# A change to a kernel

A Trainium2 kernel in Tile. Each change is traced through the code before it is run; then its result is given, and at the end why.

## The inputs

From the reference program:

~~~python
kernel_name = 'mk_xattn_ffn_d1_seqx_r2_6088c4'
~~~

The reference program's inputs, by name, type and shape:

~~~text
x: float32 [2, 2048, 512]
ctx_1024: float32 [2, 128, 512]
mask_Bx1xSxS2_fk0: float32 [2, 1, 2048, 128]
L0_xattn_wq_w: float32 [512, 512]
L0_xattn_wq_b: float32 [512]
L0_xattn_wk_w: float32 [512, 512]
L0_xattn_wk_b: float32 [512]
L0_xattn_wv_w: float32 [512, 512]
L0_xattn_wv_b: float32 [512]
L0_xattn_wo_w: float32 [512, 512]
L0_xattn_wo_b: float32 [512]
L0_ffn_w_freq_real: float32 [512, 512]
L0_ffn_w_freq_imag: float32 [512, 512]
L0_ffn_bias: float32 [512]
~~~

## The kernel

This version passes the check below.

~~~python
import math
from contextlib import ExitStack
import concourse.bass as bass
import concourse.tile as tile
from concourse import mybir
from concourse.masks import make_identity
from concourse._compat import with_exitstack
FP = mybir.dt.float32
AF = mybir.ActivationFunctionType
ALU = mybir.AluOpType
AX = mybir.AxisListType
P = 128
LN_EPS = 1e-5
MASKED = -1e9
UNIT = -MASKED
@with_exitstack
def kernel_body(
    ctx: ExitStack,
    tc: tile.TileContext,
    x: bass.AP,
    enc: bass.AP,
    mask: bass.AP,
    wq_w: bass.AP,
    wq_b: bass.AP,
    wk_w: bass.AP,
    wk_b: bass.AP,
    wv_w: bass.AP,
    wv_b: bass.AP,
    wo_w: bass.AP,
    wo_b: bass.AP,
    wf_re: bass.AP,
    wf_im: bass.AP,
    ffn_b: bass.AP,
    dft_cos: bass.AP,
    dft_sin: bass.AP,
    out: bass.AP,
):
    nc = tc.nc
    B, S, D = x.shape
    K = enc.shape[1]
    DH = 32
    H = D // DH
    NC = D // P
    NR = P // DH
    HH = H // 2
    TG = 4
    GQ = TG * P
    assert K == P and S % GQ == 0 and NC == 4 and NR == 4
    SCALE = 1.0 / math.sqrt(DH)
    const = ctx.enter_context(tc.tile_pool(name="const", bufs=1))
    big = ctx.enter_context(tc.tile_pool(name="big", bufs=1))
    work = ctx.enter_context(tc.tile_pool(name="work", bufs=2))
    small = ctx.enter_context(tc.tile_pool(name="small", bufs=4))
    ps_sc = ctx.enter_context(
        tc.tile_pool(name="ps_sc", bufs=2, space=bass.MemoryType.PSUM)
    )
    ps_tp = ctx.enter_context(
        tc.tile_pool(name="ps_tp", bufs=2, space=bass.MemoryType.PSUM)
    )
    ps_mm = ctx.enter_context(
        tc.tile_pool(name="ps_mm", bufs=2, space=bass.MemoryType.PSUM)
    )
    HD = D // 2
    HC = NC // 2
    def big_tile(tag, bufs, name):
        return big.tile([P, NC, D], FP, tag=tag, bufs=bufs, name=name)
    def chunks(rows):
        return rows.rearrange("(c p) n -> p c n", p=P)
    def const_tile(shape, name):
        return const.tile(shape, FP, tag=name, name=name)
    ident = const_tile([P, P], "ident")
    make_identity(nc, ident)
    ctx.enter_context(tc.manual_schedule())
    flip = const_tile([P, P], "flip")
    nc.vector.tensor_copy(flip, ident[:, P - 1 :: -1])
    power = const_tile([P, TG], "power")
    nc.vector.memset(power, -0.5)
    ngroups = B * S // GQ
    last = ngroups - 1
    def place(i):
        return divmod(i * GQ, S)
    rows, groups, masks = {}, {}, {}
    def load_rows(i):
        b, q0 = place(i)
        rows[i] = []
        for t in range(TG):
            xt = work.tile([P, D], FP, tag="rows", bufs=TG, name=f"rows_{i}_{t}")
            nc.sync.dma_start(xt, x[b, q0 + t * P : q0 + (t + 1) * P, :])
            rows[i].append(xt)
    def load_residual(i):
        b, q0 = place(i)
        xs = groups[i] = big_tile("x", 2, f"x_{i}")
        for t in range(TG):
            nc.sync.dma_start(xs[:, t, :], x[b, q0 + t * P : q0 + (t + 1) * P, :])
    def load_mask(i):
        b, q0 = place(i)
        mt = masks[i] = work.tile([P, TG, K], FP, tag="mask", name=f"mask_{i}")
        nc.sync.dma_start(
            mt, mask[b, 0, q0 : q0 + GQ, :].rearrange("(t p) k -> p t k", p=P)
        )
    bk = const_tile([P, NC], "bk")
    bq = const_tile([P, NC], "bq")
    wk = big_tile("qT", 2, "wk")
    wv = big_tile("qT", 2, "wv")
    wq = const_tile([P, NC, D], "wq")
    nc.scalar.dma_start(wk[:, :HC, :], chunks(wk_w[:HD, :]))
    enc_sb = []
    for b in range(B):
        e = work.tile([P, D], FP, tag="norm", bufs=3, name=f"enc_{b}")
        nc.sync.dma_start(e, enc[b])
        enc_sb.append(e)
    nc.sync.dma_start(wk[:, HC:, :], chunks(wk_w[HD:, :]))
    nc.scalar.dma_start(bk, wk_b.rearrange("(c p) -> p c", p=P))
    nc.scalar.dma_start(bq, wq_b.rearrange("(c p) -> p c", p=P))
    nc.scalar.dma_start(wq, chunks(wq_w))
    load_rows(0)
    load_mask(0)
    load_rows(1)
    nc.sync.dma_start(wv, chunks(wv_w))
    bv = const_tile([P, D], "bv")
    nc.sync.dma_start(bv, wv_b.partition_broadcast(P))
    wr = big_tile("x", 2, "wr")
    wi = big_tile("x", 2, "wi")
    row0 = const_tile([1, 2, D], "row0")
    nc.sync.dma_start(row0[:, 0, :], wf_re[0:1, :])
    nc.sync.dma_start(row0[:, 1, :], wf_im[0:1, :])
    nc.sync.dma_start(wr[:, :HC, :], chunks(wf_re[1 : HD + 1, :]))
    nc.sync.dma_start(wr[:, HC:, :], chunks(wf_re[HD:, :]))
    nc.sync.dma_start(wi[:, :HC, :], chunks(wf_im[1 : HD + 1, :]))
    nc.sync.dma_start(wi[:, HC:, :], chunks(wf_im[HD:, :]))
    dft = big_tile("pt", 6, "dft")
    nc.sync.dma_start(dft[:, :HC, :], chunks(dft_cos[HD:, :]))
    nc.sync.dma_start(dft[:, HC:, :], chunks(dft_sin[HD:, :]))
    wo = const_tile([P, NC, D], "wo")
    nc.sync.dma_start(wo, chunks(wo_w))
    bo = const_tile([P, D], "bo")
    nc.sync.dma_start(bo, wo_b.partition_broadcast(P))
    bf = const_tile([P, D], "bf")
    nc.sync.dma_start(bf, ffn_b.partition_broadcast(P))
    def transpose_rows(dst, src, name, eng):
        ps = ps_tp.tile([P, NC, P], FP, tag="tp", name=f"tp_{name}")
        for c in range(NC):
            nc.tensor.transpose(ps[:, c, :], src[:, c * P : (c + 1) * P], ident)
        if eng is nc.scalar:
            nc.scalar.copy(dst, ps)
        else:
            eng.tensor_copy(dst, ps)
    def chain(name, lhs, rhs, width=D):
        ps = ps_mm.tile([P, D], FP, tag="mm", name=name)
        for c in range(NC):
            nc.tensor.matmul(
                ps[:, :width], lhs(c), rhs(c), start=(c == 0), stop=(c == NC - 1)
            )
        return ps[:, :width]
    def statistics(xt, mv, name):
        st = small.tile([P, 6], FP, tag="st", name=f"st_{name}")
        nc.vector.bn_stats(st, xt)
        nc.vector.bn_aggr(mv, st)
    def inverse_deviations(rstd, var):
        nc.gpsimd.tensor_scalar(rstd, var, LN_EPS, None, ALU.add)
        nc.gpsimd.tensor_tensor(rstd, rstd, power[:, : rstd.shape[1]], ALU.pow)
    def normalize(dst, src, mv, rstd):
        nc.vector.tensor_scalar(
            dst, src, mv[:, 0:1], rstd, ALU.subtract, ALU.mult
        )
    rels, stats, xnTs, qTs = {}, {}, {}, {}
    def relative(i, t, eng):
        xt = rows[i][t]
        d = work.tile([P, D], FP, tag="rel", bufs=4, name=f"rel_{i}_{t}")
        eng.tensor_scalar(d, xt, xt[:, 0:1], None, ALU.subtract)
        rels.setdefault(i, []).append(d)
    def query_statistics(i, first, end):
        if first == 0:
            mv = small.tile([P, TG, 2], FP, tag="mv", name=f"mv_{i}")
            rstd = small.tile([P, TG], FP, tag="rstd", name=f"rstd_{i}")
            stats[i] = mv, rstd
        mv, rstd = stats[i]
        for t in range(first, end):
            statistics(rels[i][t], mv[:, t, :], f"a{i}_{t}")
        if i == 0:
            inverse_deviations(rstd[:, first:end], mv[:, first:end, 1])
        elif end == TG:
            inverse_deviations(rstd, mv[:, :, 1])
    def query_norm(i, t):
        mv, rstd = stats[i]
        normalize(rels[i][t], rels[i][t], mv[:, t, :], rstd[:, t : t + 1])
    def query_transposes(i, t):
        if t == 0:
            xnTs[i] = big_tile("xnT", 1, f"xnT_{i}")
        transpose_rows(
            xnTs[i][:, :, t * P : (t + 1) * P], rels[i][t], f"a{i}_{t}", nc.scalar
        )
    class Queries:
        def __init__(self, i, g):
            self.i, self.g = i, g
        def pe(self):
            i, g = self.i, self.g
            if g == 0:
                qTs[i] = big_tile("qT", 2, f"qT_{i}")
            self.ps = chain(
                f"q_{i}_{g}",
                lambda c: wq[:, c, g * P : (g + 1) * P],
                lambda c: xnTs[i][:, c, :],
            )
        def evict(self):
            nc.scalar.activation(
                qTs[self.i][:, self.g, :],
                self.ps,
                AF.Identity,
                bias=bq[:, self.g : self.g + 1],
            )
        on_vector = False
    weights = {}
    def scores(i, t):
        b = place(i)[0]
        sc = [
            ps_sc.tile([P, 2, NC, K], FP, tag="sc", name=f"sc_{i}_{t}_{hf}")
            for hf in range(2)
        ]
        for g in range(NC):
            for r in range(NR):
                rows = slice(r * DH, (r + 1) * DH)
                nc.tensor.matmul(
                    sc[r // 2][:, r % 2, g, :],
                    qTs[i][rows, g, t * P : (t + 1) * P],
                    kT[rows, g, b * K : (b + 1) * K],
                    start=True,
                    stop=True,
                )
        return sc
    class Softmax:
        def __init__(self, i, t, hf, sc):
            self.n = f"{i}_{t}_{hf}"
            self.sc = sc
            self.mrow = masks[i][:, t, :].unsqueeze(1).to_broadcast([P, HH, K])
        def masked(self):
            self.w = work.tile([P, HH, K], FP, tag="w", bufs=5, name=f"w_{self.n}")
            nc.vector.tensor_tensor(
                self.w, self.sc.rearrange("p r g k -> p (r g) k"), self.mrow, ALU.mult
            )
        def maxima(self):
            w = self.w
            nc.vector.scalar_tensor_tensor(w, w, 0.0, w, ALU.is_equal, ALU.subtract)
            self.nmax = small.tile([P, HH], FP, tag="nmax", name=f"nmax_{self.n}")
            nc.vector.tensor_reduce(self.nmax, w, AX.X, ALU.min)
            nc.vector.tensor_scalar(self.nmax, self.nmax, UNIT, None, ALU.mult)
        def exponentials(self):
            w = self.w
            self.den = small.tile([P, HH], FP, tag="den", name=f"den_{self.n}")
            for h in range(HH):
                nc.scalar.activation(
                    w[:, h, :],
                    w[:, h, :],
                    AF.Exp,
                    bias=self.nmax[:, h : h + 1],
                    scale=-UNIT,
                    accum_out=self.den[:, h : h + 1],
                )
        def divided(self):
            w = self.w
            rden = small.tile([P, HH], FP, tag="rden", name=f"rden_{self.n}")
            nc.vector.reciprocal(rden, self.den)
            nc.gpsimd.tensor_tensor(
                w, w, rden.unsqueeze(2).to_broadcast([P, HH, K]), ALU.mult
            )
    pts = {}
    def transposed_weights(i, t, first, end):
        if t == 0 and first == 0:
            pts[i] = [big_tile("pt", 6, f"pt_{i}_{g}") for g in range(NC)]
        ws = weights[i, t]
        for g in range(first, end):
            ps = ps_tp.tile([P, NR, P], FP, tag="tp", name=f"tpw_{i}_{t}_{g}")
            for r in range(NR):
                nc.tensor.transpose(
                    ps[:, r, :], ws[r // 2].w[:, (r % 2) * NC + g, :], ident
                )
            nc.scalar.copy(pts[i][g][:, :, t * P : (t + 1) * P], ps)
    cTs = {}
    def context(i, first, end):
        b = place(i)[0]
        if first == 0:
            cTs[i] = big_tile("cT", 1, f"cT_{i}")
        cT = cTs[i]
        for g in range(first, end):
            ps = ps_mm.tile([P, GQ], FP, tag="mm", name=f"c_{i}_{g}")
            for r in range(NR):
                h = g * NR + r
                nc.tensor.matmul(
                    ps[r * DH : (r + 1) * DH, :],
                    v[:, b, h * DH : (h + 1) * DH],
                    pts[i][g][:, r, :],
                    start=True,
                    stop=True,
                )
            nc.scalar.copy(cT[:, g, :], ps)
    def output_bias(i):
        xs = groups[i]
        for t in range(TG):
            nc.gpsimd.tensor_tensor(xs[:, t, :], xs[:, t, :], bo, ALU.add)
    fstats = {}
    class Project:
        def __init__(self, i, t):
            self.i, self.t = i, t
        def pe(self):
            i, t = self.i, self.t
            self.ps = chain(
                f"o_{i}_{t}",
                lambda c: cTs[i][:, c, t * P : (t + 1) * P],
                lambda c: wo[:, c, :],
            )
        def evict(self):
            xt = groups[self.i][:, self.t, :]
            nc.vector.tensor_tensor(xt, self.ps, xt, ALU.add)
        on_vector = True
    def ffn_statistics(i, t):
        n = f"f{i}_{t}"
        mv = small.tile([P, 2], FP, tag="mvf", name=f"mv_{n}")
        rstd = small.tile([P, 1], FP, tag="rstdf", name=f"rstd_{n}")
        statistics(groups[i][:, t, :], mv, n)
        inverse_deviations(rstd, mv[:, 1:2])
        fstats[i, t] = mv, rstd
    norms, nTs = {}, {}
    def ffn_norm(i, t):
        xt = groups[i][:, t, :]
        mv, rstd = fstats.pop((i, t))
        n = work.tile([P, D], FP, tag="norm", bufs=3, name=f"norm_f{i}_{t}")
        normalize(n, xt, mv, rstd)
        nc.gpsimd.tensor_tensor(xt, xt, bf, ALU.add)
        norms[i, t] = n
    def ffn_transposes(i, t):
        nTs[i, t] = work.tile([P, NC, P], FP, tag="nT", name=f"nT_{i}_{t}")
        transpose_rows(nTs[i, t], norms.pop((i, t)), f"f{i}_{t}", nc.scalar)
    class Ffn:
        def __init__(self, i, t):
            self.i, self.t = i, t
        def pe(self):
            nT = nTs.pop((self.i, self.t))
            self.ps = chain(
                f"y_{self.i}_{self.t}",
                lambda c: nT[:, c, :],
                lambda c: m_ffn[:, c, :],
            )
        def evict(self):
            b, q0 = place(self.i)
            xt = groups[self.i][:, self.t, :]
            nc.vector.tensor_tensor(xt, self.ps, xt, ALU.add)
            nc.sync.dma_start(
                out[b, q0 + self.t * P : q0 + (self.t + 1) * P, :], xt
            )
        on_vector = True
    encT = work.tile([P, NC, B * K], FP, tag="w", bufs=5, name="encT")
    kT = const_tile([P, NC, B * K], "kT")
    v = const_tile([P, B, D], "v")
    def keys():
        nc.scalar.mul(bk, bk, SCALE / UNIT)
        for b in range(B):
            transpose_rows(
                encT[:, :, b * K : (b + 1) * K], enc_sb[b], f"enc_{b}", nc.vector
            )
        for g in range(NC):
            ps = chain(
                f"k_{g}",
                lambda c: wk[:, c, g * P : (g + 1) * P],
                lambda c: encT[:, c, :],
                B * K,
            )
            nc.scalar.activation(
                kT[:, g, :], ps, AF.Identity, bias=bk[:, g : g + 1], scale=SCALE / UNIT
            )
    class Values:
        def __init__(self, b):
            self.b = b
        def pe(self):
            self.ps = chain(
                f"v_{self.b}",
                lambda c: encT[:, c, self.b * K : (self.b + 1) * K],
                lambda c: wv[:, c, :],
            )
        def evict(self):
            nc.vector.tensor_tensor(v[:, self.b, :], self.ps, bv, ALU.add)
        on_vector = True
    m_ffn = const_tile([P, NC, D], "m_ffn")
    half = big_tile("pt", 6, "half")
    cols = big.tile([P, 4, HC, HD], FP, tag="cT", bufs=1, name="cols")
    class FoldRows:
        def __init__(self, name, t, other, sign, c):
            self.name, self.t, self.other, self.sign = name, t, other, sign
            self.c = c
        def pe(self):
            t, c = self.t, self.c
            self.low = ps_mm.tile([P, D], FP, tag="mm", name=f"low_{self.name}_{c}")
            nc.tensor.matmul(
                self.low, flip, t[:, HC - 1 - c, :], start=True, stop=True
            )
        def evict(self):
            t, c = self.t, self.c
            total, high = t[:, HC - 1 - c, :], t[:, HC + c, :]
            nc.vector.tensor_tensor(total, self.low, high, ALU.add)
            if c == 0:
                nc.vector.tensor_copy(total[0:1, :], high[0:1, :])
            nc.vector.tensor_tensor(high, high, self.low, ALU.subtract)
            if c == 0:
                nc.vector.tensor_scalar(
                    high[0:1, :], row0[:, self.other, :], self.sign, None, ALU.mult
                )
        on_vector = True
    def fold_columns():
        up, down = slice(HD + 1, D), slice(HD - 1, 0, -1)
        rp, rm, ip, im = wr[:, :HC, :], wr[:, HC:, :], wi[:, :HC, :], wi[:, HC:, :]
        for k, (x1, x2, op, first) in enumerate(
            (
                (rp[:, :, up], rp[:, :, down], ALU.add, rp[:, :, HD : HD + 1]),
                (im[:, :, up], im[:, :, down], ALU.add, im[:, :, HD : HD + 1]),
                (ip[:, :, down], ip[:, :, up], ALU.subtract, rp[:, :, 0:1]),
                (rm[:, :, up], rm[:, :, down], ALU.subtract, im[:, :, 0:1]),
            )
        ):
            nc.vector.tensor_tensor(cols[:, k, :, 1:], x1, x2, op)
            nc.vector.tensor_copy(cols[:, k, :, 0:1], first)
    class Half:
        def __init__(self, what, g):
            self.what, self.g = what, g
        def pe(self):
            what, g = self.what, self.g
            self.ps = chain(
                f"half_{what}_{g}",
                lambda i: cols[
                    :,
                    2 * what + i // HC,
                    HC - 1 - i if i < HC else i - HC,
                    g * P : (g + 1) * P,
                ],
                lambda i: dft[:, i, :],
            )
        def evict(self):
            nc.scalar.copy(half[:, self.what * HC + self.g, :], self.ps)
        on_vector = False
    class FfnMatrix:
        def __init__(self, g):
            self.g = g
        def pe(self):
            g = self.g
            self.ps = chain(
                f"m_{g}",
                lambda i: half[:, i, g * P : (g + 1) * P],
                lambda i: dft[:, i, :],
            )
        def evict(self):
            nc.scalar.mul(m_ffn[:, self.g, :], self.ps, 1.0 / D)
        on_vector = False
    carried = []
    def run(job):
        job.pe()
        job.evict()
    def call(work):
        for f, *args in work:
            f(*args)
    def slot(i, t, chains, turned=None, early=(), pool=(), on_a=(), on_b=(), on_c=(), end=()):
        first, second, third = chains
        sc = scores(i, t)
        halves = weights[i, t] = [Softmax(i, t, hf, sc[hf]) for hf in range(2)]
        halves[0].masked()
        while carried:
            carried.pop(0).evict()
        call(pool)
        call(early)
        halves[0].maxima()
        def start(job):
            if job:
                job.pe()
                if not job.on_vector:
                    job.evict()
        def finish(job):
            if job and job.on_vector:
                job.evict()
        start(first)
        if turned:
            transposed_weights(*turned, 0, NC // 2)
        halves[0].exponentials()
        halves[1].masked()
        finish(first)
        call(on_a)
        halves[1].maxima()
        start(second)
        if turned:
            transposed_weights(*turned, NC // 2, NC)
        halves[1].exponentials()
        halves[0].divided()
        finish(second)
        call(on_b)
        if third:
            third.pe()
            if end:
                third.evict()
            else:
                carried.append(third)
        call(end)
        halves[1].divided()
        call(on_c)
    keys()
    for t in range(TG):
        relative(0, t, nc.vector)
        query_statistics(0, t, t + 1)
        if t > 0:
            query_norm(0, t - 1)
    query_norm(0, TG - 1)
    for t in range(TG):
        query_transposes(0, t)
        relative(1, t, nc.gpsimd)
    query_statistics(1, 0, TG)
    for t in range(TG):
        query_norm(1, t)
    folds = [
        FoldRows(name, w, other, sign, c)
        for name, w, other, sign in (("wr", wr, 1, -1.0), ("wi", wi, 0, 1.0))
        for c in range(HC)
    ]
    for g in range(NC):
        run(Queries(0, g))
        if g > 0:
            run(folds[g - 1])
    halves_of = [Half(what, g) for what in range(2) for g in range(HC)]
    m = [FfnMatrix(g) for g in range(NC)]
    none = [None] * TG
    for i in range(ngroups):
        p, pp, n, nn = i - 1, i - 2, i + 1, i + 2
        has_n, has_nn = n <= last, nn <= last
        q = [Queries(n, g) for g in range(NC)] if has_n else none
        q_nn = Queries(nn, 0) if has_nn else None
        o = [Project(p, t) for t in range(TG)] if p >= 0 else none
        f_pp = [Ffn(pp, t) for t in range(TG)] if pp >= 0 else none
        f_p = Ffn(p, 0) if p >= 0 else None
        if i == 0:
            first, second = [Values(0), Values(1), q[0]], [q[1], q[2], q[3]]
            third, fourth = halves_of[:3], [halves_of[3], m[0], q_nn]
        else:
            if i == 1:
                first, second = [m[1], m[2], q[1]], [q[2], q[3], m[3]]
            else:
                first, second = [f_pp[1], f_pp[2], q[1]], [q[2], q[3], f_pp[3]]
            third, fourth = o[:3], [o[3], f_p, q_nn]
            if not has_n:
                first, second = [f_pp[1], f_pp[2], None], [f_pp[3], o[0], None]
                third, fourth = [o[1], o[2], None], [o[3], f_p, None]
        def ahead(*work):
            return list(work) if has_nn else []
        def behind(*work):
            return list(work) if p >= 0 else []
        def before(*work):
            return list(work) if pp >= 0 else []
        call(ahead((load_rows, nn)))
        if has_n:
            load_mask(n)
        call(before((load_residual, p)))
        slot(
            i,
            0,
            first,
            turned=(p, TG - 1) if p >= 0 else None,
            early=(
                [(query_transposes, n, t) for t in range(TG)]
                if i == 0
                else before((ffn_transposes, pp, 1), (ffn_transposes, pp, 2))
            ),
            pool=ahead(*[(relative, nn, t, nc.gpsimd) for t in range(TG)]),
            on_b=before((ffn_norm, pp, 3)) + ahead((query_statistics, nn, 0, 2)),
            on_c=ahead((query_statistics, nn, 2, TG)),
            end=(
                [(run, folds[3])] if i == 0 else [(context, p, 0, 2 if has_n else NC)]
            ),
        )
        slot(
            i,
            1,
            second,
            turned=(i, 0),
            early=(behind((context, p, 2, NC)) if has_n else [])
            + before((ffn_transposes, pp, 3)),
            pool=behind((output_bias, p)) if p > 0 else [],
            on_b=([(fold_columns,)] if i == 0 else [])
            + ahead((query_norm, nn, 0), (query_norm, nn, 1)),
        )
        if i == 0:
            load_residual(0)
            nc.vector.memset(dft[0:1, HC, :], 1.0)
        slot(
            i,
            2,
            third,
            turned=(i, 1),
            early=ahead((query_transposes, nn, 0), (query_transposes, nn, 1)),
            pool=behind((output_bias, p)) if p == 0 else [],
            on_b=behind((ffn_statistics, p, 0))
            + ahead((query_norm, nn, 2), (query_norm, nn, 3))
            + behind((ffn_norm, p, 0)),
            on_c=behind((ffn_statistics, p, 1)),
        )
        if i == last:
            load_residual(last)
        slot(
            i,
            3,
            fourth,
            turned=(i, 2),
            early=ahead((query_transposes, nn, 2), (query_transposes, nn, 3))
            + behind((ffn_transposes, p, 0)),
            on_a=behind((ffn_statistics, p, 2)),
            on_b=behind((ffn_statistics, p, 3), (ffn_norm, p, 1)),
            on_c=behind((ffn_norm, p, 2)),
        )
    while carried:
        carried.pop(0).evict()
    p = last - 1
    f = [Ffn(p, t) for t in range(TG)]
    ffn_transposes(p, 1)
    ffn_transposes(p, 2)
    run(f[1])
    ffn_norm(p, 3)
    run(f[2])
    ffn_transposes(p, 3)
    output_bias(last)
    run(f[3])
    transposed_weights(last, TG - 1, 0, NC)
    context(last, 0, NC)
    o = [Project(last, t) for t in range(TG)]
    f = [Ffn(last, t) for t in range(TG)]
    for t in range(TG):
        run(o[t])
        ffn_statistics(last, t)
        ffn_norm(last, t)
        if t >= 2:
            ffn_transposes(last, t - 2)
    for t in range(TG):
        run(f[t])
        if t + 2 < TG:
            ffn_transposes(last, t + 2)
_INS = [
    "x",
    "ctx_1024",
    "mask_Bx1xSxS2_fk0",
    "L0_xattn_wq_w",
    "L0_xattn_wq_b",
    "L0_xattn_wk_w",
    "L0_xattn_wk_b",
    "L0_xattn_wv_w",
    "L0_xattn_wv_b",
    "L0_xattn_wo_w",
    "L0_xattn_wo_b",
    "L0_ffn_w_freq_real",
    "L0_ffn_w_freq_imag",
    "L0_ffn_bias",
]
def kernel(**inputs):
    import numpy as np
    import concourse.bacc as bacc
    from concourse.bass_utils import run_bass_kernel_spmd
    arrays = {f"in_{n}_dram": np.ascontiguousarray(inputs[n]) for n in _INS}
    d = arrays["in_x_dram"].shape[-1]
    turn = np.arange(d)
    angle = 2.0 * np.pi * (np.outer(turn, turn) % d) / d
    arrays["dft_cos_dram"] = np.cos(angle).astype(np.float32)
    arrays["dft_sin_dram"] = np.sin(angle).astype(np.float32)
    nc = bacc.Bacc("TRN2", target_bir_lowering=False, num_devices=1)
    args = [
        nc.dram_tensor(n, a.shape, mybir.dt.from_np(a.dtype), kind="ExternalInput").ap()
        for n, a in arrays.items()
    ]
    shape = arrays["in_x_dram"].shape
    args.append(nc.dram_tensor("out_0_dram", shape, FP, kind="ExternalOutput").ap())
    with tile.TileContext(nc) as tc:
        kernel_body(tc, *args)
    r = run_bass_kernel_spmd(nc, [arrays], core_ids=[0])
    return r.results[0]["out_0_dram"]
~~~

## The check

Each version is built for the chip and then run in the instruction-level simulator with its race detector on. The run must end, and the outputs must be finite and agree with the reference within bounds. A version can fail by a data race, a semaphore race, a deadlock, NaN or inf, wrong values, a read of memory that it has not written, or a refusal by the build. The simulator fills memory that was never written with NaN and refuses most reads of bytes that still belong to an earlier tile. Tile gives a tile its slot at its first write; tiles of one tag take their slots in the order in which the code first writes them, while other ready work may be reordered; a deadlock over slots is found when the kernel is built.

## Change 1, to the kernel above

~~~diff
--- before.py
+++ after.py
@@ -343,7 +343,9 @@
         def evict(self):
             b, q0 = place(self.i)
             xt = groups[self.i][:, self.t, :]
-            nc.vector.tensor_tensor(xt, self.ps, xt, ALU.add)
+            nc.vector.scalar_tensor_tensor(
+                xt, self.ps, 1.0 / D, xt, ALU.mult, ALU.add
+            )
             nc.sync.dma_start(
                 out[b, q0 + self.t * P : q0 + (self.t + 1) * P, :], xt
             )
@@ -415,39 +417,49 @@
                 (rm[:, :, up], rm[:, :, down], ALU.subtract, im[:, :, 0:1]),
             )
         ):
-            nc.vector.tensor_tensor(cols[:, k, :, 1:], x1, x2, op)
-            nc.vector.tensor_copy(cols[:, k, :, 0:1], first)
-    class Half:
-        def __init__(self, what, g):
-            self.what, self.g = what, g
+            nc.gpsimd.tensor_tensor(cols[:, k, :, 1:], x1, x2, op)
+            nc.gpsimd.tensor_copy(cols[:, k, :, 0:1], first)
+    class Mirrored:
+        def __init__(self, name, lhs, dst):
+            self.name, self.lhs, self.dst = name, lhs, dst
         def pe(self):
-            what, g = self.what, self.g
-            self.ps = chain(
-                f"half_{what}_{g}",
-                lambda i: cols[
-                    :,
-                    2 * what + i // HC,
-                    HC - 1 - i if i < HC else i - HC,
-                    g * P : (g + 1) * P,
-                ],
-                lambda i: dft[:, i, :],
+            ps = ps_mm.tile([P, D], FP, tag="mm", name=self.name)
+            even, self.odd = ps[:, : HD + 1], ps[:, HD + 1 :]
+            for i in range(NC):
+                nc.tensor.matmul(
+                    even if i < HC else self.odd,
+                    self.lhs(i),
+                    dft[:, i, : HD + 1] if i < HC else dft[:, i, 1:HD],
+                    start=(i % HC == 0),
+                    stop=(i % HC == HC - 1),
+                )
+            one = ps_tp.tile([P, 1], FP, tag="tp", name=f"one_{self.name}")
+            nc.tensor.matmul(one, self.lhs(HC), ident[:, 0:1], start=True, stop=True)
+            add = small.tile([P, 1], FP, tag="add", name=f"add_{self.name}")
+            nc.scalar.copy(add, one)
+            nc.scalar.activation(
+                self.dst[:, : HD + 1], even, AF.Identity, bias=add
             )
         def evict(self):
-            nc.scalar.copy(half[:, self.what * HC + self.g, :], self.ps)
-        on_vector = False
-    class FfnMatrix:
-        def __init__(self, g):
-            self.g = g
-        def pe(self):
-            g = self.g
-            self.ps = chain(
-                f"m_{g}",
-                lambda i: half[:, i, g * P : (g + 1) * P],
-                lambda i: dft[:, i, :],
-            )
-        def evict(self):
-            nc.scalar.mul(m_ffn[:, self.g, :], self.ps, 1.0 / D)
-        on_vector = False
+            low, high = self.dst[:, 1:HD], self.dst[:, D - 1 : HD : -1]
+            nc.vector.tensor_tensor(high, low, self.odd, ALU.subtract)
+            nc.vector.tensor_tensor(low, low, self.odd, ALU.add)
+        on_vector = True
+    def half_of(what, g):
+        return Mirrored(
+            f"half_{what}_{g}",
+            lambda i: cols[
+                :,
+                2 * what + i // HC,
+                HC - 1 - i if i < HC else i - HC,
+                g * P : (g + 1) * P,
+            ],
+            half[:, what * HC + g, :],
+        )
+    def m_of(g):
+        return Mirrored(
+            f"m_{g}", lambda i: half[:, i, g * P : (g + 1) * P], m_ffn[:, g, :]
+        )
     carried = []
     def run(job):
         job.pe()
@@ -517,10 +529,9 @@
     ]
     for g in range(NC):
         run(Queries(0, g))
-        if g > 0:
-            run(folds[g - 1])
-    halves_of = [Half(what, g) for what in range(2) for g in range(HC)]
-    m = [FfnMatrix(g) for g in range(NC)]
+        run(folds[g])
+    h = [half_of(what, g) for what in range(2) for g in range(HC)]
+    m = [m_of(g) for g in range(NC)]
     none = [None] * TG
     for i in range(ngroups):
         p, pp, n, nn = i - 1, i - 2, i + 1, i + 2
@@ -531,11 +542,11 @@
         f_pp = [Ffn(pp, t) for t in range(TG)] if pp >= 0 else none
         f_p = Ffn(p, 0) if p >= 0 else None
         if i == 0:
-            first, second = [Values(0), Values(1), q[0]], [q[1], q[2], q[3]]
-            third, fourth = halves_of[:3], [halves_of[3], m[0], q_nn]
+            first, second = [Values(0), Values(1), q[0]], q[1:]
+            third, fourth = [h[2], h[3], None], [m[0], m[1], q_nn]
         else:
             if i == 1:
-                first, second = [m[1], m[2], q[1]], [q[2], q[3], m[3]]
+                first, second = [m[2], m[3], q[1]], [q[2], q[3], None]
             else:
                 first, second = [f_pp[1], f_pp[2], q[1]], [q[2], q[3], f_pp[3]]
             third, fourth = o[:3], [o[3], f_p, q_nn]
@@ -564,10 +575,9 @@
             ),
             pool=ahead(*[(relative, nn, t, nc.gpsimd) for t in range(TG)]),
             on_b=before((ffn_norm, pp, 3)) + ahead((query_statistics, nn, 0, 2)),
-            on_c=ahead((query_statistics, nn, 2, TG)),
-            end=(
-                [(run, folds[3])] if i == 0 else [(context, p, 0, 2 if has_n else NC)]
-            ),
+            on_c=ahead((query_statistics, nn, 2, TG))
+            + ([(fold_columns,)] if i == 0 else []),
+            end=behind((context, p, 0, 2 if has_n else NC)),
         )
         slot(
             i,
@@ -577,18 +587,18 @@
             early=(behind((context, p, 2, NC)) if has_n else [])
             + before((ffn_transposes, pp, 3)),
             pool=behind((output_bias, p)) if p > 0 else [],
-            on_b=([(fold_columns,)] if i == 0 else [])
-            + ahead((query_norm, nn, 0), (query_norm, nn, 1)),
+            on_b=ahead((query_norm, nn, 0), (query_norm, nn, 1)),
+            end=[(run, h[0])] if i == 0 else [],
         )
         if i == 0:
             load_residual(0)
-            nc.vector.memset(dft[0:1, HC, :], 1.0)
         slot(
             i,
             2,
             third,
             turned=(i, 1),
-            early=ahead((query_transposes, nn, 0), (query_transposes, nn, 1)),
+            early=ahead((query_transposes, nn, 0), (query_transposes, nn, 1))
+            + ([(run, h[1])] if i == 0 else []),
             pool=behind((output_bias, p)) if p == 0 else [],
             on_b=behind((ffn_statistics, p, 0))
             + ahead((query_norm, nn, 2), (query_norm, nn, 3))
~~~

### Trace

1. Hunks in order.
- `Ffn.evict`: add becomes `scalar_tensor_tensor(xt, self.ps, 1.0 / D, xt, mult, add)`; one "mm" bank, the "x" tile.
- `fold_columns`: the eight operations move from VectorE to GpSimd; reads `wr`, `wi`, writes `cols` (tag "cT").
- `Half` and `FfnMatrix` become `Mirrored`: "mm" bank split into columns 0..256 and 257..511, new [P,1] PSUM tile of tag "tp", new small tag "add", writes `half` or `m_ffn`.
- `run(folds[g])` for all four g before the loop.
- Group 0 and 1 chain lists rearranged; group 0's fourth list now has m[0], m[1]; group 1 has m[2], m[3].
- Slot (0,0): `end` empty, `fold_columns` in `on_c`. Slot (0,1): `end` runs h[0]. The memset of `dft[0:1, HC, :]` goes. Slot (0,2): h[1] in `early`.

2. Scale of `Ffn`. `nc.scalar.mul(m_ffn..., 1.0 / D)` is gone, so `m_ffn` is D times larger. The operand order matches `scalar_tensor_tensor(w, w, 0.0, w, is_equal, subtract)`: (ps · 1/D) + xt. The bias `bf` and the residual are in `xt` and are not scaled. All Ffn jobs use this one `evict`. One input is PSUM and one is SBUF, within the one-PSUM-input limit stated in the Trainium skill's "PSUM — Partial Sum Buffer". Exact.

3. GpSimd folding. Can it reach the operands? `wr`, `wi`, `cols` are SBUF tiles, so the PSUM ban does not apply. Shapes: `up` = 257..511, 255 columns; `down` = 255..1, 255 columns; `cols[:, k, :, 1:]` is 255. The reversed step is an ordinary along-partition step of the access pattern. Same arithmetic; the partitions are each core's own. Closed.

4. Width of `Mirrored`. HD = 256. `even` is 257 columns, `odd` is `ps[:, 257:]` = 255; `dft[:, i, : 257]` and `dft[:, i, 1:256]` = 255. Total 512 fp32, one bank. Column 257 is byte 1028, a multiple of 4.

5. Accumulation flags. Trips: i=0 even start; i=1 even stop; i=2 odd start; i=3 odd stop. Does the start of i=2 spoil `even`? It clears the bits of the bank but not the data, and the even group has finished. Then i=3 adds on columns whose bits i=2 set. The groups are sequential, so nothing is lost. `one` is a separate tile, start and stop together.

6. Arithmetic. The dft tile holds cos and sin of rows 256..511 as functions of n. Cos gives the same value at n and 512-n; sin gives the opposite. n=0 and n=256 have sin 0. Host row 256 of sin is sin(π·odd) about 1e-16, or 0, so the removed ones row contributes nothing through `odd`. The old ones row added row 0 of lhs(HC) to every column. Now `one` = Σp lhs(HC)[p, m]·ident[p, 0] = lhs(HC)[0, m], added as `bias=add` to columns 0..256, then carried to the mirror. For half, lhs(2) is `cols[:, 2*what+1, 0, ...]`, the old partner of `dft[:, HC]`. For m it is `half[:, 2, ...]`, again the old partner.

7. Mirror write. `low` = dst 1..255, `high` = dst 511 down to 257, both 255. Element n=1 pairs with 511, n=255 with 257. `high` = low - odd is written before `low` is altered; low + odd is written in place. Column 0 and column 256 come from the activation only. All 512 columns are written. The second VectorE operation's overwrite follows the first's read on one in-order engine, with Tile's dependencies on both. Does `high` read `low` early? It depends on the ScalarE activation, a tracked write.

8. PSUM collisions. ScalarE reads `one` and then `even`; `one` is issued after the last odd matmul, and matmuls complete in order. VectorE reads `odd` of the same bank only after ScalarE's activation has produced `low`. No two engines touch the bank together, and Tile guards by bank as well.

9. Who writes `cols` before h[0]? Folds 0..3 run in the prologue, each after Queries(0,g), with `wr`, `wi`, `row0` loaded earlier. `fold_columns` runs in slot (0,0) `on_c`, after fold 3; h[0] comes in slot (0,1) `end`. h[1] follows in slot (0,2) `early`, h[2] and h[3] are its first and second chains. m[0] and m[1] in slot (0,3) read `half[:, 0..3]`, all evicted by `finish(second)` of slot (0,2). m[2], m[3] are in slot (1,0). The first `Ffn(0,0)` is in slot (1,3). Closed.

10. Job protocol. `on_vector = True`: `start` calls pe only, `finish` calls evict once; `run` does both. `even` is evacuated in pe, which is before evict in each path. Slot (0,0) has now an empty `end`, so q[0] = Queries(1,0) is carried and evicted in slot (0,1) after `masked`. Its first consumer is scores(1,0). Slot (0,2) and slot (1,1) have third None, guarded by `if third`. `q[1:]` has three elements, unpacked correctly. Queries(2,0) is still in slot (0,3), followed by q[1], q[2], q[3] in group 1.

11. "mm", 2 slots. Slot (0,1): carried q[0] is released before q[1]'s evict; then q[1], q[2], q[3] each evict at once, then h[0]. In slot (0,2), h[1] is released in `early`, h[2] is held from start to finish, then h[3]. At most one Mirrored tile is open, so PE never waits on an eviction placed behind itself. "tp": `one` is evacuated by the very next ScalarE copy; the other tp tiles are also evacuated by ScalarE in issue order.

12. "pt", 6 slots, first-write order: dft, pt_0_0..pt_0_3 (slot (0,1)), then half. In slot (0,1) the transposed weights write all four before h[0] in `end`. That is six exactly. pts[1] first writes occur in slot (1,1): pts[0] is read by context(0,0,2) in slot (1,0) and by context(0,2,4) in slot (1,1) `early`, before `turned`. dft and half end with m[3] in slot (1,0). No cycle.

13. "cT", 1 slot: cols is last read by h[3] in slot (0,2); cT_0 is first written in slot (1,0) `end`. "x", 2 slots: x_0 is loaded before slot (0,2), after `fold_columns` in program order. Can the SP queue holding that load block the GpSimd folding? GpSimd waits, among others, on relative(2), whose rows were requested by `load_rows(nn)` earlier on SP, and on PE transposes of rel_1; neither needs x_0. "xnT": xnT_2 in slot (0,2) follows Queries(1,3) in slot (0,1).

14. Space: "add" costs four [P,1] buffers, about 128 bytes a partition. Large tiles sum to about 96 + 43 + 50 = 189 KiB of about 208, so it fits. The "tp" slot stays one bank.

15. Weighing. The value questions (dropped ones row, 1/D, mirror) all cancel exactly, and in pool `big` every slot wait points backwards. The riskiest new access is the one-column read of `lhs(HC)` replacing the ones row; it is closed by `nc.tensor.matmul(one, self.lhs(HC), ident[:, 0:1], start=True, stop=True)` with `bias=add`. A small doubt remains over builder limits on odd-width fp32 operands, on which the Trainium skill names nothing beyond element alignment. The forecast is a pass.

Verdict before the run: it passes the check (chance of passing: 88 in 100).

### Result

The version passed the check. It also gave the right result on a Trainium2 chip.

## Why change 1 passed

A near version deadlocked:

~~~text
DeadlockException: Deadlock detected!
Tile x_0_575 (needed by I-576, InstDMACopy from kernel.py::94) is waiting for a slot of tag 'x' of pool 'big' (bufs=2); all of that tag's slots are held by wi_123, wr_122.
Tile qT_1_382 (needed by I-388, InstActivation from kernel.py::206) is waiting for a slot of tag 'qT' of pool 'big' (bufs=2); all of that tag's slots are held by qT_0_270, wv_90.
Tile v_0_430 (needed by I-431, InstMatmult from kernel.py::151) is waiting for a slot of tag 'mm' of pool 'ps_mm' (bufs=2); all of that tag's slots are held by q_1_0_383, q_1_1_404.
If the tiles on a line above must be live at the same time, raise bufs= for their tag or give some of them another tag.
[cut]
~~~

From that version to this one:

~~~diff
--- before.py
+++ after.py
@@ -543,6 +543,6 @@
         f_p = Ffn(p, 0) if p >= 0 else None
         if i == 0:
-            first, second = [q[0], q[1], Values(0)], [q[2], q[3], h[0]]
-            third, fourth = [h[3], Values(1), None], [m[0], m[1], q_nn]
+            first, second = [Values(0), Values(1), q[0]], q[1:]
+            third, fourth = [h[2], h[3], None], [m[0], m[1], q_nn]
         else:
             if i == 1:
@@ -589,5 +589,5 @@
             pool=behind((output_bias, p)) if p > 0 else [],
             on_b=ahead((query_norm, nn, 0), (query_norm, nn, 1)),
-            end=[(run, h[1])] if i == 0 else [],
+            end=[(run, h[0])] if i == 0 else [],
         )
         if i == 0:
@@ -599,5 +599,5 @@
             turned=(i, 1),
             early=ahead((query_transposes, nn, 0), (query_transposes, nn, 1))
-            + ([(run, h[2])] if i == 0 else []),
+            + ([(run, h[1])] if i == 0 else []),
             pool=behind((output_bias, p)) if p == 0 else [],
             on_b=behind((ffn_statistics, p, 0))
~~~

The easiest place to break is tag "qT" (bufs=2), shared by `wk`, `wv`, `qT_0` and `qT_1`. `qT_0` takes the slot of `wk`, so `qT_1` needs the slot of `wv`, free only after `Values(0)` and `Values(1)` have read it. `first, second = [Values(0), Values(1), q[0]], q[1:]` issues both readers before `Queries(1, 0)`, whose `evict` is the first write of `qT_1`.

The near version put `[q[0], q[1], Values(0)]` first and `Values(1)` in the third list. Its message shows the cycle: `qT_1_382` waits while `qT_0_270` and `wv_90` hold the tag; `q_1_0_383` and `q_1_1_404` hold both "mm" banks because their evictions write `qT_1`; `v_0_430`, whose matmuls read `wv`, waits for an "mm" bank. The `x_0_575` line, with `wi_123` and `wr_122` as holders, is likely a consequence: `fold_columns`, their last reader, comes after the blocked work of slot (0,0).

The rule comes from the message and the code: a slot is freed only after its tile's last reader, and that reader must not need a bank held by the waiter. The passing kernel before the change had the same protection, `[Values(0), Values(1), q[0]]`.

The trace in hindsight. One clause of step 11 is false: not every other "tp" tile is evacuated by ScalarE, since `keys()` passes `nc.vector` to `transpose_rows` for the two `encT` transposes. These come in the prologue, before any `one` tile, so the conclusion stands. The forecast held, but the slots of "qT" were never followed: step 10 traces when `q[0]` is carried and evicted, step 11 counts "mm", steps 12 and 13 count "pt", "cT", "x" and "xnT". Step 15's "every slot wait points backwards" therefore rested on a guess for "qT"; the list order makes it true. Steps 4 to 7 decided the values: 257 + 255 = 512 columns, and row 0 of `lhs(HC)` restored through `bias=add`. Recounted, 96 + 43 + 50 = 189 KiB stands, as do the six "pt" slots. The result settles step 15's doubt about odd-width fp32 operands, in the simulator and on the chip.

To carry over. When jobs are reordered while a weight tile shares a tag with a later result tile that needs its slot, check that every reader of the weight is issued before the first write of that result, and that no reader needs a PSUM bank held by a job waiting to write it.
